# PSUM budget of the edge-scoring phase: a third buffer for the transposed differences, with the two linear-term buffers sharing one bank

A Trainium2 kernel in raw Bass, reviewed for correctness before it was run.

## The reference

~~~python
import numpy as np
import jax
import jax.numpy as jnp
def _softmax(x, axis=-1):
    return jax.nn.softmax(x, axis=axis)
def _gelu(x):
    return jax.nn.gelu(x, approximate=True)
def _silu(x):
    return jax.nn.silu(x)
def _sigmoid(x):
    return jax.nn.sigmoid(x)
def _layernorm(x, axis=-1, eps=1e-05):
    m = jnp.mean(x, axis=axis, keepdims=True)
    v = jnp.var(x, axis=axis, keepdims=True)
    return (x - m) / jnp.sqrt(v + eps)
def _scatter_add(tgt, idx, src, axis=0):
    return tgt.at[idx].add(src)
def _segment_sum(src, seg, n):
    return jax.ops.segment_sum(src, seg, n)
kernel_name = 'mk_gnn_ffn_d1_gnn_r8_1947c7'
def setup_inputs(seed: int=0):
    np.random.seed(seed)
    _w = jnp.asarray
    def _rec_inputs():
        import jax
        import jax.numpy as jnp
        _gk = jax.random.key(seed)
        x = -6.415e-05 + 1 * jax.random.normal(jax.random.fold_in(_gk, 1), (2500, 512), jnp.float32)
        src = jax.random.randint(jax.random.fold_in(_gk, 2), (40000,), 0, 2500, jnp.int32)
        dst = jax.random.randint(jax.random.fold_in(_gk, 3), (40000,), 0, 2500, jnp.int32)
        _o = jnp.argsort(dst, stable=True)
        src = src[_o]
        dst = dst[_o]
        return (x, src, dst)
    x, src, dst = _rec_inputs()
    def _L0_gnn_setup():
        import jax, jax.numpy as jnp
        import numpy as np
        N = 2500
        E = 40000
        F_IN = 512
        HEADS = 8
        D = 64
        ALPHA = 0.2
        EPS = 1e-16
        def _gat_forward(x, edge_index, W_e, W_r, a):
            src = edge_index[0]
            dst = edge_index[1]
            h_e = jnp.einsum('nf,hfd->hnd', x, W_e)
            h_r = jnp.einsum('nf,hfd->hnd', x, W_r)
            a_src, a_dst, a_dif, a_abs, a_prd = jnp.split(a, 5, axis=1)
            s_src = jnp.einsum('hnd,hd->hn', h_e, a_src)[:, src]
            s_dst = jnp.einsum('hnd,hd->hn', h_e, a_dst)[:, dst]
            hr_src = h_r[:, src]
            hr_dst = h_r[:, dst]
            diff = hr_dst - hr_src
            score = s_src + s_dst + jnp.einsum('hed,hd->he', diff, a_dif) + jnp.einsum('hed,hd->he', jnp.abs(diff), a_abs) + jnp.einsum('hed,hd->he', hr_src * hr_dst, a_prd)
            alpha = jax.nn.leaky_relu(score, negative_slope=ALPHA)
            alpha_t = alpha.T
            m = jax.ops.segment_max(alpha_t, src, num_segments=N)
            ex = jnp.exp(alpha_t - m[src])
            denom = jax.ops.segment_sum(ex, src, num_segments=N)[src]
            att = ex / (denom + EPS)
            msg = att[:, :, None] * jnp.transpose(h_e[:, dst], (1, 0, 2))
            out = jax.ops.segment_sum(msg, src, num_segments=N)
            return out.reshape(N, HEADS * D)
        key = jax.random.key(seed)
        k1, k2, k3, k4, k5 = jax.random.split(key, 5)
        x = jax.random.normal(k1, (N, F_IN), dtype=jnp.float32)
        edge_index = jax.random.randint(k2, (2, E), 0, N, dtype=jnp.int64)
        s_w = np.sqrt(2.0 / (F_IN + D))
        W_e = jax.random.normal(k3, (HEADS, F_IN, D), dtype=jnp.float32) * s_w
        W_r = jax.random.normal(k4, (HEADS, F_IN, D), dtype=jnp.float32) * s_w
        s_a = np.sqrt(2.0 / (1 + 5 * D))
        a = jax.random.normal(k5, (HEADS, 5 * D), dtype=jnp.float32) * s_a
        return {'x': x, 'edge_index': edge_index, 'W_e': W_e, 'W_r': W_r, 'a': a}
    _L0_gnn_all = _L0_gnn_setup()
    _L0_gnn_in = {k: v for k, v in _L0_gnn_all.items() if k in ('W_e', 'W_r', 'a')}
    del _L0_gnn_all
    def _L0_ffn_setup():
        import jax, jax.numpy as jnp
        import numpy as np
        B, L, D, H, E, K = (8, 1024, 512, 256, 8, 2)
        SCALE = 0.02
        key = jax.random.key(seed)
        ks = jax.random.split(key, 6)
        return {'x': jax.random.normal(ks[0], (B, L, D), dtype=jnp.float32), 'Wg': jax.random.normal(ks[1], (D, E), dtype=jnp.float32) * SCALE, 'W1': jax.random.normal(ks[2], (E, D, H), dtype=jnp.float32) * SCALE, 'b1': jax.random.normal(ks[3], (E, H), dtype=jnp.float32) * SCALE, 'W2': jax.random.normal(ks[4], (E, H, D), dtype=jnp.float32) * SCALE, 'b2': jax.random.normal(ks[5], (E, D), dtype=jnp.float32) * SCALE}
    _L0_ffn_all = _L0_ffn_setup()
    _L0_ffn_in = {k: v for k, v in _L0_ffn_all.items() if k in ('Wg', 'W1', 'b1', 'W2', 'b2')}
    del _L0_ffn_all
    return {'x': x, 'src': src, 'dst': dst, 'L0_gnn_W_e': _L0_gnn_in['W_e'], 'L0_gnn_W_r': _L0_gnn_in['W_r'], 'L0_gnn_a': _L0_gnn_in['a'], 'L0_ffn_Wg': _L0_ffn_in['Wg'], 'L0_ffn_W1': _L0_ffn_in['W1'], 'L0_ffn_b1': _L0_ffn_in['b1'], 'L0_ffn_W2': _L0_ffn_in['W2'], 'L0_ffn_b2': _L0_ffn_in['b2']}
def reference(x, src, dst, L0_gnn_W_e, L0_gnn_W_r, L0_gnn_a, L0_ffn_Wg, L0_ffn_W1, L0_ffn_b1, L0_ffn_W2, L0_ffn_b2):
    import jax
    import jax.numpy as jnp
    def _L0_gnn_ref(x, edge_index, W_e, W_r, a):
        import jax, jax.numpy as jnp
        import numpy as np
        N = 2500
        E = 40000
        F_IN = 512
        HEADS = 8
        D = 64
        ALPHA = 0.2
        EPS = 1e-16
        def _gat_forward(x, edge_index, W_e, W_r, a):
            src = edge_index[0]
            dst = edge_index[1]
            h_e = jnp.einsum('nf,hfd->hnd', x, W_e)
            h_r = jnp.einsum('nf,hfd->hnd', x, W_r)
            a_src, a_dst, a_dif, a_abs, a_prd = jnp.split(a, 5, axis=1)
            s_src = jnp.einsum('hnd,hd->hn', h_e, a_src)[:, src]
            s_dst = jnp.einsum('hnd,hd->hn', h_e, a_dst)[:, dst]
            hr_src = h_r[:, src]
            hr_dst = h_r[:, dst]
            diff = hr_dst - hr_src
            score = s_src + s_dst + jnp.einsum('hed,hd->he', diff, a_dif) + jnp.einsum('hed,hd->he', jnp.abs(diff), a_abs) + jnp.einsum('hed,hd->he', hr_src * hr_dst, a_prd)
            alpha = jax.nn.leaky_relu(score, negative_slope=ALPHA)
            alpha_t = alpha.T
            m = jax.ops.segment_max(alpha_t, src, num_segments=N)
            ex = jnp.exp(alpha_t - m[src])
            denom = jax.ops.segment_sum(ex, src, num_segments=N)[src]
            att = ex / (denom + EPS)
            msg = att[:, :, None] * jnp.transpose(h_e[:, dst], (1, 0, 2))
            out = jax.ops.segment_sum(msg, src, num_segments=N)
            return out.reshape(N, HEADS * D)
        return _gat_forward(x, edge_index, W_e, W_r, a)
    def _L0_ffn_ref(x, Wg, W1, b1, W2, b2):
        import jax, jax.numpy as jnp
        import numpy as np
        B, L, D, H, E, K = (8, 1024, 512, 256, 8, 2)
        SCALE = 0.02
        b, l, d = x.shape
        xt = x.reshape(-1, d)
        T = xt.shape[0]
        gate = jax.nn.softmax(xt @ Wg, axis=-1)
        topv, topi = jax.lax.top_k(gate, K)
        topv = topv / (jnp.sum(topv, axis=-1, keepdims=True) + 1e-06)
        scores = jnp.zeros((T, E), dtype=xt.dtype).at[jnp.arange(T)[:, None], topi].set(topv)
        out = jnp.zeros_like(xt)
        for e in range(E):
            h = jax.nn.gelu(xt @ W1[e] + b1[e], approximate=False)
            ye = h @ W2[e] + b2[e]
            out = out + ye * scores[:, e:e + 1]
        return out.reshape(b, l, d)
    edge_index = jnp.stack([src, dst])
    x = x + _L0_gnn_ref(_layernorm(x, axis=-1), edge_index, L0_gnn_W_e, L0_gnn_W_r, L0_gnn_a)
    x = x + _L0_ffn_ref(_layernorm(x, axis=-1)[None], L0_ffn_Wg, L0_ffn_W1, L0_ffn_b1, L0_ffn_W2, L0_ffn_b2)[0]
    return x
_drawn_inputs = setup_inputs
def setup_inputs(seed=0):
    import zlib
    import numpy as np
    out = dict(_drawn_inputs(seed))
    spreads = {}
    factors = {'L0_ffn_b1': 25.5, 'L0_ffn_b2': 4.487}
    for name, (base, spread) in spreads.items():
        noise = np.random.default_rng([zlib.crc32(name.encode()), seed]).standard_normal(out[name].shape)
        drawn = base * np.exp(spread * noise) if base else spread * noise
        out[name] = jnp.asarray(drawn.astype(out[name].dtype))
    for name, factor in factors.items():
        out[name] = (out[name] * factor).astype(out[name].dtype)
    return out
~~~

## The kernel before

This version passed the check below.

Parts that the change does not touch are left out, as marked.

~~~python
from contextlib import ExitStack
import concourse.bass as bass
from concourse import mybir
F32 = mybir.dt.float32
BF16 = mybir.dt.bfloat16
I32 = mybir.dt.int32
U32 = mybir.dt.uint32
U16 = mybir.dt.uint16
ALU = mybir.AluOpType
ACT = mybir.ActivationFunctionType
AX_X = mybir.AxisListType.X
P = 128
N = 2500
F = 512
NB = -(-N // P)
TAIL = N - (NB - 1) * P
HEADS = 8
D = F // HEADS
CH = F // P
E = 40000
EROWS = 80
EC = E // EROWS
Q = 336
GT = 4
G = Q // GT
STRIPS = 14
TG = G // STRIPS
SQ = Q // STRIPS
L = SQ * P
LC = GT * P
TW = F + HEADS
RADIX = 4096
PAD = RADIX - 1
TOP = (NB * P - 1) * RADIX + PAD
SLOPE = 0.2
EPS = 1e-5
BIG = 1.0e30
EXPERTS = 8
HID = 256
HCH = HID // P
NT = (2 * N + EXPERTS * (P - 1)) // P
STAT_LAG = 4
STAT_PARTS = (slice(0, 4), slice(4, 12), slice(12, NB))
RING, FLAT, LRING, SOON = 5, 3, 4, 1
ORDER = [(tg, st) for tg in range(TG) for st in range(STRIPS)]
KEY_TURNS = ((16, "r", 0), (16, "e", 2), (18, "r", 0), (18, "e", 3))
assert EROWS * EC == E and Q * P >= E + (NB - 1) * (P - 1) and STRIPS * TG == G and EROWS <= 96 and EC <= F
AHEAD = 6
HOME = GT * TW + F
WIDE_AT = (GT - 1) * TW
ROWS_ROOM = 2 * CH * LC * 2 + (RING - FLAT) * HOME
ROOM = NB * 3 * F // 2
SLOTS = 2
HW = D + 1
def message_tile(n):
    return (G - 1 - n) * GT
def bcast(ap, axis, n):
    ap = ap.unsqueeze(axis)
    shape = list(ap.shape)
    shape[axis] = n
    return ap.to_broadcast(shape)
class Space:
    def __init__(self, nc, ctx):
        self.nc, self.ctx = nc, ctx
    def sb(self, name, shape, dt=F32):
        return self.ctx.enter_context(self.nc.sbuf_tensor(name, shape, dt))
    def ps(self, name, shape, dt=F32):
        return self.ctx.enter_context(self.nc.psum_tensor(name, shape, dt))
class Chain:
    def __init__(self, sem):
        self.sem, self.count = sem, 0
    def on(self, eng):
        def link(ins):
            self.mark(ins)
            eng.wait_ge(self.sem, self.count)
        return link
    def mark(self, ins):
        self.count += 1
        ins.then_inc(self.sem, 1)
def settle_roots(dve, link, mv, var, root, rstd, shift):
    link(dve.reciprocal(rstd, root))
    link(dve.tensor_tensor(rstd, rstd, var, ALU.mult))
    link(dve.tensor_tensor(root, rstd, root, ALU.add))
    link(dve.tensor_scalar(root, root, 0.5, None, ALU.mult))
    link(dve.reciprocal(rstd, root))
    return dve.scalar_tensor_tensor(shift, mv, -1.0, rstd, ALU.mult, ALU.mult)
def project_and_sort(nc, k, sem, x, src, dst, we, wr, a, table_d, both_d, he_d, local_d):
    x_sb, hrs = k["x_sb"], k["hrs"]
    XB, SB, XT, AR = 6, 6, 4, 4
    with ExitStack() as ctx:
        s = Space(nc, ctx)
        part_of = lambda n: k["rows"][:, n * CH * F:(n + 1) * CH * F]
        w_e = part_of(0).rearrange("p (c f) -> p c f", c=CH)
        w_r = part_of(1).rearrange("p (c f) -> p c f", c=CH)
        a_all = s.sb("a_all", [P, HEADS, 4 * D])
        prod = part_of(2).rearrange("p (c h d) -> p c h d", c=CH, h=HEADS)
        lin = s.sb("lin", [P, CH, 2 * HEADS])
        dif = s.sb("dif", [P, CH, HEADS])
        st = s.sb("st", [P, NB, 6])
        mv = s.sb("mv", [P, NB, 2])
# ... lines 101 to 136 left out
        part_b = key[0][:, :].bitcast(I32)[:, 0:Q]
        t_ps = s.ps("t_ps", [P, 2, F])
        r_ps = s.ps("r_ps", [P, 2, F])
        e_ps = s.ps("e_ps", [P, 2, F])
        l_ps = s.ps("l_ps", [P, F])
        k_ps = s.ps("k_ps", [P, F])
        xin = [sem(f"x_in{c}") for c in range(5)]
        wrin, wein, ain = sem("w_r_in"), sem("w_e_in"), sem("a_in")
# ... lines 145 to 246 left out
        def on_scalar(act):
# ... lines 248 to 260 left out
            def normalise(b):
# ... lines 262 to 264 left out
                act.activation(xn[:, b % 2, :], x_sb[:, b, :], ACT.Identity, bias=move[:, b:b + 1],
                               scale=rstd[:, b:b + 1]).then_inc(xn_ready, 1)
            def turned(b):
                act.wait_ge(tp, b + 1)
                if b >= XT:
# ... lines 270 to 302 left out
            normalise(1)
            turned(0)
            for t in range(14, NB):
                tally(t)
            for b in range(NB):
# ... lines 308 to 313 left out
                if b + 1 < NB:
                    turned(b + 1)
                keep_rows(b)
                if b >= 1:
# ... lines 318 to 561 left out
            link(dve.tensor_copy(whole_b.rearrange("e (p c) -> e p c", c=CH),
                                 k_ps[:, :].rearrange("e (c p) -> e p c", c=CH)[:, 0:G, :]))
            link(dve.tensor_scalar(part_b, whole_b, PAD, None, ALU.bitwise_and))
            link(dve.tensor_scalar(pad_b, part_b, float(PAD), None, ALU.is_equal))
            link(dve.scalar_tensor_tensor(k["target"][:, :], pad_b, float(-PAD), part_b, ALU.mult, ALU.add))
            dve.nop().then_inc(extracted, 1)
            link(dve.tensor_copy(whole, turn_in[:, :]))
            link(dve.tensor_scalar(part, whole, PAD, None, ALU.bitwise_and))
            link(dve.tensor_scalar(is_pad, part, float(PAD), None, ALU.is_equal))
            link(dve.tensor_scalar(part, whole, 12, P - 1, ALU.logical_shift_right, ALU.bitwise_and))
            dve.wait_ge(xn_ready, NB)
            link(dve.scalar_tensor_tensor(k["local_rows"][:, :], is_pad, float(P), part, ALU.mult, ALU.add))
            dve.nop().then_inc(extracted, 1)
            link(dve.tensor_scalar(part, whole, 12, None, ALU.logical_shift_right))
            link(dve.scalar_tensor_tensor(segment[:, :], part, 2.0, is_pad, ALU.mult, ALU.add))
            dve.nop().then_inc(key_out, 1)
            mark(dve.tensor_tensor(k["runs"][:, 1:F], segment[:, 1:F], segment[:, 0:F - 1], ALU.is_equal))
            split_lins()
            link(dve.tensor_scalar(k["tile_block_i"][:, :], whole_b, 19, None, ALU.logical_shift_right))
            link(dve.tensor_scalar(part_b, whole_b, 12, P - 1, ALU.logical_shift_right, ALU.bitwise_and))
            link(dve.scalar_tensor_tensor(k["local"][:, :], pad_b, float(P), part_b, ALU.mult, ALU.add))
            dve.wait_ge(key_turned, 6)
            link(dve.tensor_tensor(k["runs"][:, 0:1], segment[:, 0:1], k_ps[:, 0:1], ALU.is_equal))
            link(dve.memset(k["runs"][0:1, 0:1], 0.0))
            dve.wait_ge(k["dve_chain"].sem, k["dve_chain"].count)
            dve.nop().then_inc(extracted, 1)
        return dict(sync=on_sync, gpsimd=on_gpsimd, scalar=on_scalar, tensor=on_tensor, vector=on_vector)
def score_edges(nc, k, sem, a, table_d, both_d, local_d, he_d, early_d):
    PICK_AT, LEAD_AT = 2, 2 + TG + 1
    hrs, lins, att = k["hrs"], k["lins"], k["att"]
    raw, heads, cin = k["raw_a"], k["heads"], k["cin"]
    with ExitStack() as ctx:
        s = Space(nc, ctx)
        half = 2 * CH * LC
        ab, uv = (k["rows"][:, n * half:(n + 1) * half].rearrange("p (r c j) -> p r c j", r=2, c=CH) for n in range(2))
        gd_more = k["rows"][:, 2 * half:].rearrange("p (r w) -> p r w", w=HOME)
        home_of = lambda n: k["gd"][:, n % RING, :] if n % RING < FLAT else gd_more[:, n % RING - FLAT, :]
        rows_of = lambda n: home_of(n)[:, 0:GT * TW].rearrange("p (t w) -> p t w", w=TW)
        spread = k["spread"]
        hot = s.sb("hot_t", [P, 2, LC], BF16)
        home = k["x_sb"][:, :, :].rearrange("p b f -> p (b f)")[:, FLAT * HOME:]
        first = home[:, 0:LC]
        lin_sum = s.sb("lin_sum", [P, GT, HEADS])
        extra = s.sb("extra", [P, 2, GT, CH, 16, 2])
        spare = extra[0:1, :, :, :, :, :].rearrange("p r t c s h -> p (r t c s h)")
        hm = spare[:, 0:4 * P].rearrange("p (n c h s) -> p n c h s", n=4, c=CH, h=2)
        run = spare[:, 4 * P:6 * P].rearrange("p (n c h s) -> p n c h s", n=2, c=CH, h=2)
        al = s.sb("al", [P, L])
        pen = s.sb("pen", [P, L + 1], BF16)
        lead = s.sb("lead", [P, L], BF16)
        fw = s.sb("fw", [P, L])
        fpart = s.sb("fpart", [P, TG])
        ends = s.sb("ends", [P, 4])
        carry = s.sb("carry", [P, 2])
        gs_ps = s.ps("gs_ps", [P, 3, F])
        d_ps = s.ps("d_ps", [P, 2, LC])
        sc_ps = s.ps("sc_ps", [P, LC])
        lin_ps = s.ps("lin_ps", [P, 2, F])
        lin_row = lin_ps[:, 0, :]
        picked = sem("runs_picked")
        got, locs = k["rows_in"], k["locals_in"]
        lin_summed = sem("lin_summed")
        hots, gathered, dready, dturned = sem("hot_ready"), sem("src_rows"), sem("diff_ready"), sem("diff_turned")
        abr, ur, vr, red, extras = sem("abs_ready"), sem("u_ready"), sem("v_ready"), sem("reduced"), sem("extras_ready")
        kept = sem("strip_kept")
        early_out = [sem(f"early_out{j}") for j in range(RING)]
        ask, rows_up, cols_down = sem("carry_ask"), sem("carry_rows"), sem("carry_cols")
        shift_done, exped, att_turned, att_kept = sem("max_subtracted"), sem("exped"), sem("att_turned"), sem("att_kept")
        k.update(att_turned=att_turned, att_kept=att_kept)
        order = ORDER
        use = lambda n, t: GT * n + t + min(max(n - PICK_AT + 1, 0), TG + 1)
        def on_sync(sp):
            def keep_early(n):
                tg, st = order[n]
                lo = (st * TG + tg) * P
                sp.wait_ge(got[n % RING], 16 * GT * (n // RING + 1))
                sp.dma_start(early_d[lo:lo + P, :], home_of(n)[:, GT * TW:]).then_inc(early_out[n % RING], 16)
            for n in range(LRING, G):
                tg, st = order[n]
                sp.wait_ge(hots, n - LRING + 1)
                sp.dma_start(spread[:, n % LRING, :], local_d[st * TG + tg, :].partition_broadcast(P)).then_inc(locs[n % LRING], 16)
                keep_early(n - LRING)
            for n in range(G - LRING, G):
                keep_early(n)
            sp.wait_ge(dturned, CH * G)
            sp.wait_ge(extras, G)
            sp.wait_ge(red, G)
            for j in range(RING):
                sp.wait_ge(early_out[j], 16 * len(range(j, G, RING)))
            for n in range(AHEAD):
                lo = message_tile(n) // GT * P
                sp.dma_start(k["msg_rows"][:, n, (GT - 1) * F:], early_d[lo:lo + P, :]).then_inc(k["msg_row_loaded"][n], 16)
        def on_gpsimd(pool):
            for n in range(SOON, G):
                tg, st = order[n]
                r = n % RING
                if n >= RING:
                    pool.wait_ge(dturned, CH * (n - RING) + CH)
                    pool.wait_ge(extras, n - RING + 1)
                    pool.wait_ge(early_out[r], 16 * (n // RING))
                q = (st * TG + tg) * GT
                for t in range(GT):
                    wide = t == GT - 1
                    pool.indirect_dma_start(home_of(n)[:, t * TW:HOME if wide else (t + 1) * TW], None, both_d if wide else table_d,
                                            bass.IndirectOffsetOnAxis(ap=k["target"][:, q + t:q + t + 1], axis=0)).then_inc(got[r], 16)
            for j in range(FLAT, RING):
                pool.wait_ge(early_out[j], 16 * len(range(j, G, RING)))
            pool.wait_ge(dturned, CH * G)
            pool.wait_ge(extras, G)
            pool.wait_ge(red, G)
            for n in range(AHEAD):
                q = message_tile(n)
                for t in range(GT - 1):
                    pool.indirect_dma_start(k["msg_rows"][:, n, t * F:(t + 1) * F], None, he_d,
                                            bass.IndirectOffsetOnAxis(ap=k["target"][:, q + t:q + t + 1], axis=0)).then_inc(k["msg_rows_in"][n], 16)
        def on_vector(dve):
            link = k["dve_chain"].on(dve)
            mark = k["dve_chain"].mark
            def one_hot(n):
                dve.wait_ge(locs[n % LRING], 16 * (n // LRING + 1))
                dve.tensor_scalar(hot[:, n % 2, :], spread[:, n % LRING, :], k["line"][:, :], None, ALU.is_equal).then_inc(hots, 1)
            def subtract(n, t):
                if t == 0:
                    dve.wait_ge(got[n % RING], 16 * GT * (n // RING + 1))
                dve.wait_ge(gathered, GT * n + t + 1)
                row = rows_of(n)[:, t, 0:F]
                dve.tensor_tensor(row, row, gs_ps[:, use(n, t) % 3, :], ALU.subtract).then_inc(dready, 1)
            def times(n, c):
                dve.wait_ge(ur, CH * n + c + 1)
                dve.tensor_tensor(uv[:, n % 2, c, :], uv[:, n % 2, c, :], ab[:, n % 2, c, :], ALU.mult).then_inc(vr, 1)
            def sum_lin(n):
                dve.tensor_reduce(lin_sum[:, :, :], lin_ps[:, n % 2, 0:GT * 3 * HEADS].rearrange("p (t i h) -> p t h i", t=GT, i=3),
                                  AX_X, ALU.add).then_inc(lin_summed, 1)
            def add_lin(n):
                tg, st = order[n]
                if tg >= 2 and st == 0:
                    dve.wait_ge(red, STRIPS * (tg - 1))
                dve.wait_ge(lin_summed, n + 1)
                dve.tensor_tensor(extra[:, tg % 2, :, :, st, :], lin_sum[:, :, :].rearrange("p t (c h) -> p t c h", c=CH),
                                  rows_of(n)[:, :, F:TW].rearrange("p t (c h) -> p t c h", c=CH), ALU.add).then_inc(extras, 1)
            def penalties(t):
                n = t + PICK_AT
                width = LC if t < TG else 1
                dve.wait_ge(picked, t + 1)
                dve.tensor_scalar(pen[:, t * LC:t * LC + width], gs_ps[:, (use(n, 0) - 1) % 3, 0:width], -1.0, BIG,
                                  ALU.add, ALU.mult).then_inc(dready, 1)
            def lead_penalties(tg):
                lo, hi = tg * LC, (tg + 1) * LC
                if tg == 0:
                    dve.wait_ge(dready, use(TG + PICK_AT, 0))
                    mark(dve.memset(lead[:, 0:1], 0.0))
                    link(dve.tensor_tensor_scan(lead[:, 1:hi], pen[:, 1:hi], pen[:, 1:hi], 0.0, ALU.min, ALU.min))
                else:
                    link(dve.tensor_tensor_scan(lead[:, lo:hi], pen[:, lo:hi], pen[:, lo:hi], lead[:, lo - 1:lo], ALU.min, ALU.min))
                if tg == TG - 1:
                    mark(dve.tensor_tensor(ends[:, 0:1], lead[:, L - 1:L], pen[:, 0:1], ALU.add))
                    link(dve.tensor_tensor(ends[:, 2:3], lead[:, L - 1:L], pen[:, L:L + 1], ALU.add))
            def strip_scores(tg, step):
                lo, hi = tg * LC, (tg + 1) * LC
                if step == 0:
                    dve.wait_ge(kept, tg + 1)
                    link(dve.scalar_tensor_tensor(al[:, lo:hi], al[:, lo:hi], SLOPE, al[:, lo:hi], ALU.mult, ALU.max))
                if step == 1:
                    before = -BIG if tg == 0 else fw[:, lo - 1:lo]
                    link(dve.tensor_tensor_scan(fw[:, lo:hi], pen[:, lo:hi], al[:, lo:hi], before, ALU.add, ALU.max))
                if step == 2:
                    link(dve.tensor_tensor(first, al[:, lo:hi], lead[:, lo:hi], ALU.add))
                if step == 3:
                    link(dve.tensor_reduce(fpart[:, tg:tg + 1], first, AX_X, ALU.max))
            one_hot(0)
            link(dve.memset(extra[:, :, :, :, :, :], 0.0))
            inside = lambda n: 0 <= n < G
            for n in range(G + 2):
                if 0 <= n - PICK_AT <= TG:
                    penalties(n - PICK_AT)
                if n < G:
                    subtract(n, 0)
                if inside(n - 2):
                    times(n - 2, 3)
                if n < G:
                    subtract(n, 1)
                if n + 1 < G:
                    one_hot(n + 1)
                if inside(n - 1):
                    times(n - 1, 0)
                if n < G:
                    subtract(n, 2)
# ... lines 749 to 770 left out
            dve.wait_ge(k["dve_chain"].sem, k["dve_chain"].count)
            mark(dve.tensor_copy(ends[:, 1:2], fw[:, L - 1:L]))
            link(dve.tensor_reduce(ends[:, 3:4], fpart[:, :], AX_X, ALU.max))
            dve.nop().then_inc(ask, 1)
            dve.wait_ge(rows_up, 1)
            link(dve.tensor_copy(hm[:, :, :, :, :].rearrange("p n c h s -> p (n c) h s"),
                                 lin_row[0:1, :].rearrange("p (x s h) -> p x h s", s=16, h=2)))
            flat = lambda t, n: t[:, n, :, :, :].rearrange("p c h s -> p (c h s)")
            mark(dve.tensor_tensor_scan(flat(run, 0), flat(hm, 0), flat(hm, 1), -BIG, ALU.add, ALU.max))
            link(dve.tensor_tensor_scan(flat(run, 1)[:, ::-1], flat(hm, 2)[:, ::-1], flat(hm, 3)[:, ::-1], -BIG,
                                        ALU.add, ALU.max))
            mark(dve.tensor_copy(cin[:, 0, :, 1:16, :].rearrange("p c s h -> p c h s"), run[:, 0, :, :, 0:15]))
            link(dve.tensor_copy(cin[:, 1, :, 0:15, :].rearrange("p c s h -> p c h s"), run[:, 1, :, :, 1:16]))
            dve.nop().then_inc(ask, 1)
            dve.wait_ge(cols_down, 1)
            mark(dve.tensor_tensor(carry[:, 0:1], pen[:, 0:1], gs_ps[:, 0, 0:1], ALU.add))
            link(dve.tensor_tensor(carry[:, 1:2], pen[:, L:L + 1], gs_ps[:, 0, 1:2], ALU.add))
            for tg in range(TG - 1, -1, -1):
                lo, hi = tg * LC, (tg + 1) * LC
                link(dve.scalar_tensor_tensor(fw[:, lo:hi], lead[:, lo:hi], carry[:, 0:1], fw[:, lo:hi], ALU.add, ALU.max))
                after = carry[:, 1:2] if tg == TG - 1 else fw[:, hi:hi + 1]
                link(dve.tensor_tensor_scan(fw[:, lo:hi][:, ::-1], pen[:, lo + 1:hi + 1][:, ::-1], fw[:, lo:hi][:, ::-1],
                                            after, ALU.add, ALU.max))
                dve.tensor_tensor(al[:, lo:hi], al[:, lo:hi], fw[:, lo:hi], ALU.subtract).then_inc(shift_done, 1)
        def on_tensor(pe):
            pe.wait_ge(k["extracted"], 3)
            def pick(t):
                n = t + PICK_AT
                i = use(n, 0) - 1
                pe.wait_ge(dready, i - 2)
                width = LC if t < TG else 1
                pe.matmul(gs_ps[:, i % 3, 0:width], k["pick"][:, t, :, :, :].rearrange("p c s h -> p (c s h)"),
                          k["runs"][:, 0:width], start=True, stop=True).then_inc(picked, 1)
            def blocks_of(n):
                tg, st = order[n]
                q = (st * TG + tg) * GT
                _, blocks = nc.values_load_multi_w_load_instructions(
                    k["tile_block_i"][0:1, q:q + GT], engines=[mybir.EngineType.PE], min_val=0, max_val=NB - 1,
                    skip_runtime_bounds_check_because="a tile's block is the upper part of a source node's number")
                return blocks
            def fetch(n, t, blk):
                pe.wait_ge(hots, n + 1)
                if use(n, t) >= 3:
                    pe.wait_ge(dready, use(n, t) - 2)
                h = hot[:, n % 2, t * P:(t + 1) * P]
                for piece in range(3):
                    pe.matmul(gs_ps[:, use(n, t) % 3, :], h, hrs[:, bass.ds(blk, 1), piece, :].rearrange("p a f -> p (a f)"),
                              start=(piece == 0), stop=(piece == 2))
                if t == 0 and n >= 2:
                    pe.wait_ge(extras, n - 1)
                pe.matmul(lin_ps[:, n % 2, t * 3 * HEADS:(t + 1) * 3 * HEADS], h,
                          lins[:, bass.ds(blk, 1), :, :].rearrange("p a i f -> p (a i f)"),
                          start=True, stop=True).then_inc(gathered, 1)
            def turn(n, c):
                pe.wait_ge(dready, use(n, GT - 1) + 1)
                if CH * n + c >= 2:
                    pe.wait_ge(abr, CH * n + c - 1)
                for t in range(GT):
                    last = pe.transpose(d_ps[:, c % 2, t * P:(t + 1) * P], rows_of(n)[:, t, c * P:(c + 1) * P],
                                        k["ident"][:, :])
                last.then_inc(dturned, 1)
            def reduce(n):
                tg, st = order[n]
                if st == 0 and tg >= 1:
                    pe.wait_ge(kept, tg)
                column = slice(30 - 2 * st, 62 - 2 * st)
                final = st == STRIPS - 1
                if final:
                    pe.wait_ge(extras, n + 1)
                    for t in range(GT):
                        pe.matmul(sc_ps[:, t * P:(t + 1) * P],
                                  extra[:, tg % 2, t, :, :, :].rearrange("p c s h -> p (c s h)"), k["ident"][:, :],
                                  start=False, stop=False, skip_group_check=True)
                for c in range(CH):
                    if n == G - 1 or c == 0:
                        pe.wait_ge(vr, CH * n + (c + 1 if n == G - 1 else CH))
                    last = pe.matmul(sc_ps[32 * c:32 * (c + 1), :], heads[:, column], uv[:, n % 2, c, :],
                                     start=(st == 0), stop=final, tile_position=(0, 32 * c), skip_group_check=True)
                last.then_inc(red, 1)
            for n in range(G + 2):
                if n < G:
                    blocks = blocks_of(n)
                if 0 <= n - PICK_AT <= TG:
                    pick(n - PICK_AT)
                for t in range(GT):
                    if n < G:
                        fetch(n, t, blocks[t])
                    if 1 <= n <= G:
                        turn(n - 1, t)
                    if t == 2 and n >= 2:
                        reduce(n - 2)
            pe.wait_ge(ask, 1)
            for c in range(4):
                last = pe.transpose(lin_row[0:1, c * P:(c + 1) * P], ends[:, c:c + 1], k["ident"][:, :])
            last.then_inc(rows_up, 1)
            pe.wait_ge(ask, 2)
            for c in range(2):
                last = pe.transpose(gs_ps[:, 0, c:c + 1], cin[:, c, :, :, :].rearrange("p c s h -> p (c s h)"), k["ident"][0:1, 0:1])
            last.then_inc(cols_down, 1)
            for n in range(TG):
                tg = TG - 1 - n
                pe.wait_ge(exped, n + 1)
                if n >= 2:
                    pe.wait_ge(att_kept, n - 1)
                for t in range(GT):
                    lo = tg * LC + t * P
                    last = pe.transpose(d_ps[:, n % 2, t * P:(t + 1) * P], al[:, lo:lo + P], k["ident"][:, :])
                last.then_inc(att_turned, 1)
        def on_scalar(act):
            act.wait_ge(k["extracted"], 3)
            def weigh(n, c):
                j = n % 2
                act.wait_ge(dturned, CH * n + c + 1)
                if n >= 2:
                    act.wait_ge(red, n - 1)
                act.activation(ab[:, j, c, :], d_ps[:, c % 2, :], ACT.Abs).then_inc(abr, 1)
                act.wait_ge(abr, CH * n + c + 1)
                act.activation(uv[:, j, c, :], ab[:, j, c, :], ACT.Identity, bias=raw[:, 0, c:c + 1],
                               scale=raw[:, 1, c:c + 1]).then_inc(ur, 1)
            def keep(tg):
                act.wait_ge(red, STRIPS * (tg + 1))
                act.copy(al[:, tg * LC:(tg + 1) * LC], sc_ps[:, :]).then_inc(kept, 1)
            for n in range(G + 1):
                if n < G:
                    for c in range(CH):
                        weigh(n, c)
                if n >= STRIPS and n % STRIPS == 0:
                    keep(n // STRIPS - 1)
            for n in range(TG):
                tg = TG - 1 - n
                act.wait_ge(shift_done, n + 1)
                act.activation(al[:, tg * LC:(tg + 1) * LC], al[:, tg * LC:(tg + 1) * LC], ACT.Exp).then_inc(exped, 1)
                if n >= 1:
                    act.wait_ge(att_turned, n)
                    act.copy(att[:, (tg + 1) * GT:(tg + 2) * GT, :, :, :].rearrange("p t c s h -> p (t c s h)"),
                             d_ps[:, (n - 1) % 2, :]).then_inc(att_kept, 1)
            act.wait_ge(att_turned, TG)
            act.copy(att[:, 0:GT, :, :, :].rearrange("p t c s h -> p (t c s h)"), d_ps[:, (TG - 1) % 2, :]).then_inc(att_kept, 1)
        return dict(sync=on_sync, gpsimd=on_gpsimd, scalar=on_scalar, tensor=on_tensor, vector=on_vector)
def sum_messages(nc, k, sem, x, he_d, early_d, wg, w1, w2):
    RING, ROWS = 4, AHEAD
    GB = 4
    x_sb, acc, att = k["x_sb"], k["acc"], k["att"]
    accs = acc.rearrange("p (b h w) -> p b h w", h=HEADS, w=HW)
    st = k["st"]
    with ExitStack() as ctx:
        s = Space(nc, ctx)
        g = k["msg_rows"].rearrange("p r (t c h d) -> p r t c h d", t=GT, c=CH, h=2)
        msg = s.sb("msg", [P, RING, GT * HEADS * HW])
        msgs = msg[:, :, :].rearrange("p r (t c h w) -> p r t c h w", t=GT, c=CH, h=2)
        halves = msg[:, :, :].rearrange("p r (t j w) -> p r t j w", t=GT, j=2)
        hot = s.sb("hot", [P, RING, GT, P])
        small = s.sb("small", [P, NB * HEADS + CH * 32 + 32 + P])
        rden = small[:, 0:NB * HEADS].rearrange("p (b h) -> p b h", h=HEADS)
        mv = s.sb("mv2", [P, NB, 2])
        var = s.sb("var2", [P, NB])
        root = s.sb("root2", [P, NB])
        through_i = s.sb("tiles_through_i", [1, P], I32)
        wg_sb = small[:, NB * HEADS:NB * HEADS + CH * 32].rearrange("p (c e) -> p c e", c=CH)
        sum_parts = small[:, NB * HEADS + CH * 32:NB * HEADS + CH * 32 + 32]
        averages = small[:, NB * HEADS + CH * 32 + 32:]
        lt = hot[:, 0:2, :, :].rearrange("p r t n -> p r (t n)")
        xt = msg[:, 0:2, 0:CH * GB * P].rearrange("p r (c n) -> p r c n", c=CH)
        m_ps = s.ps("m_ps", [P, SLOTS, 2, F])
        t_ps = s.ps("t_ps2", [P, 2, F])
        g_ps = s.ps("g_ps", [P, NB + 1, EXPERTS])
        l_ps = m_ps[:, 0, :, :]
        half_of = lambda ap: ap.rearrange("p (j h) w -> p j (h w)", j=2)
        hots, summed = sem("m_weights_then_hots"), sem("m_tiles_summed_and_one")
        made = sem("m_made")
        got = k["msg_rows_in"]
# ... lines 942 to 949 left out
        SCALED_BY_ACT = (2, 7, 11, 15)
# ... lines 951 to 957 left out
        FIRST = NB - SLOTS
# ... lines 959 to 1015 left out
        def on_scalar(act):
            def evacuate(o):
# ... lines 1018 to 1021 left out
                if o + SLOTS < NB:
                    act.wait_ge(evacuated, o + 1)
                    act.copy(sums, none[:, :].unsqueeze(2).to_broadcast([P, 2, HEADS // 2 * HW])).then_inc(freed, 1)
            def turned(b):
                act.wait_ge(tp, b + 1)
                group, t = b // GB, b % GB
# ... lines 1028 to 1050 left out
            for b in range(NB):
                turned(b)
                if b % GB == 1 and b > GB:
                    keep(b // GB - 1)
# ... lines 1055 to 1177 left out
def route(nc, k, sem, xn_d, b1, b2):
    with ExitStack() as ctx:
# ... lines 1180 to 1220 left out
        te = s.sb("te", [P, NT])
        c_ps = s.ps("c2_ps", [P, 2, 512])
        s_ps = s.ps("slots_ps", [P, 2, NT2])
        ids, counted, offsets_then_slots = sem("token_ids"), sem("tokens_counted"), sem("offsets_then_slots")
        parts_then_lanes = sem("slot_parts_then_lanes")
# ... lines 1226 to 1349 left out
def experts(nc, k, sem, xn_d, pairs_d):
    R = 4
    w1, w2, b1, b2 = k["w1_sb"], k["w2_sb"], k["b1_sb"], k["b2_sb"]
    with ExitStack() as ctx:
# ... lines 1354 to 1361 left out
        y = s.sb("y", [P, R, F])
        xt_ps = s.ps("xt3_ps", [P, 2, F])
        h_ps = s.ps("h_ps", [P, 2, 512])
        y_ps = s.ps("y_ps", [P, 2, F])
        scores = s.sb("scores", [P, NB * (EXPERTS + 1)])
        total, low_first, first_slot = s.sb("score_total", [P, NB]), s.sb("low_first", [P, 2, NB]), s.sb("first_slot", [P, NB])
# ... lines 1368 to 1371 left out
        y_out = [sem(f"y_out{j}") for j in range(R)]
        turned, up_ready, xtr, up_done, bias_ready = sem("xr_turned"), sem("up_w_ready"), sem("xt3_ready"), sem("up_done"), sem("bias_ready")
        ht_ready, down_done, y_ready = sem("hid_t_ready"), sem("down_done"), sem("y_ready")
        def expert_of(n, engine):
# ... lines 1376 to 1388 left out
        def on_gpsimd(pool):
# ... lines 1390 to 1410 left out
            def step(n, r, i):
                if not (isinstance(n, int) and n + R >= NT):
                    pool.wait_ge(turned, n + 1)
                    gather(n + R, r)
                scatter(n, r, i)
# ... lines 1416 to 1425 left out
        def on_tensor(pe):
            def turn(n, r, i):
# ... lines 1428 to 1431 left out
                for c in range(CH):
                    last = pe.transpose(xt_ps[:, j, c * P:(c + 1) * P], xr[:, r, c * P:(c + 1) * P], k["ident"][:, :])
                last.then_inc(turned, 1)
            def up(n, j):
                pe.wait_ge(xtr, n + 1)
# ... lines 1437 to 1466 left out
        def on_scalar(act):
# ... lines 1468 to 1470 left out
            def step(n, r, i):
                j = r % 2
                known = isinstance(n, int)
                if not (known and n >= NT):
# ... lines 1475 to 1477 left out
                    act.copy(up_w[:, j, :, :], w1[:, bass.ds(e, 1), :, :].rearrange("p a c h -> p (a c) h")).then_inc(up_ready, 1)
                    act.wait_ge(turned, n + 1)
                    act.copy(xt[:, j, :, :], xt_ps[:, j, :].rearrange("p (c n) -> p c n", c=CH)).then_inc(xtr, 1)
                if not (known and (n == 0 or n > NT)):
# ... lines 1482 to 1549 left out
def combine(nc, k, sem, y_out, depth, pairs_d, out):
    x_sb, high = k["x_sb"], k["high_rows"]
    G, AHEAD_BLOCKS, PAIR = 4, 6, 2
    TENSOR = (6, 10, 14, 17)
    OWN = [b for b in range(NB) if b not in TENSOR]
# ... lines 1555 to 1558 left out
    PARTS = (0, 4, 7, 11, IN_W1, 17, NB - 1)
# ... lines 1560 to 1567 left out
    DIAGS = 2 * len(TENSOR)
# ... lines 1569 to 1643 left out
def kernel_body(nc, x, src, dst, we, wr, a, wg, w1, b1, w2, b2, out):
    dram = lambda name, shape, dt: nc.dram_tensor(name, shape, dt, kind="Internal").ap()
    table_d = dram("table_d", [NB * P, TW], F32)
    both_d = dram("both_d", [NB * P, TW + F], F32)
    he_d = dram("he_d", [NB * P, F], F32)
    local_d = dram("local_d", [G, LC], BF16)
    early_d = dram("early_d", [G * P, F], F32)
    xn_d = dram("xn_d", [NB * P, F], F32)
    pairs_d = dram("pairs_d", [(2 * NB + NT) * P, F], F32)
    with ExitStack() as ctx:
        s = Space(nc, ctx)
        sem = lambda name: ctx.enter_context(nc.semaphore(name))
# ... lines 1656 to 1672 left out
        with ExitStack() as graph:
# ... lines 1674 to 1685 left out
            with ExitStack() as scoring:
# ... lines 1687 to 1698 left out
                k["gd"] = flat[:, 0:rows_end].rearrange("p (r w) -> p r w", r=FLAT)
                k["spread"] = flat[:, rows_end + LC:rows_end + LC + LRING * LC // 2].bitcast(BF16).rearrange("p (r j) -> p r j", r=LRING)
                locals_at = rows_end + LC + LRING * LC // 2
                k["local_rows"] = flat[:, locals_at:locals_at + F // 2].bitcast(BF16)
                k["not_before"] = flat[:, locals_at + F // 2:locals_at + F // 2 + Q]
# ... lines 1704 to 1737 left out
        with ExitStack() as ffn:
# ... lines 1739 to 1747 left out
            route(nc, k, sem, xn_d, b1, b2)
            k.update(share_diag=w.sb("share_diag", [P, 4, 2, P]), o_ps=w.ps("o_ps", [P, 2, F]))
            ffn_on = experts(nc, k, sem, xn_d, pairs_d)
            sum_on = combine(nc, k, sem, ffn_on["y_out"], ffn_on["depth"], pairs_d, out)
# ... lines 1752 to 1770 left out
_INS = ['x', 'src', 'dst', 'L0_gnn_W_e', 'L0_gnn_W_r', 'L0_gnn_a', 'L0_ffn_Wg', 'L0_ffn_W1', 'L0_ffn_b1', 'L0_ffn_W2', 'L0_ffn_b2']
_OUTS = [((N, F), 'float32')]
def kernel(**inputs):
# ... lines 1774 to 1779 left out
    for name in _INS:
        a = _np.ascontiguousarray(inputs[name])
        arrays[f"in_{name}_dram"] = a
        args.append(nc.dram_tensor(f"in_{name}_dram", a.shape, _mybir.dt.from_np(a.dtype), kind="ExternalInput").ap())
    for i, (shape, dtype) in enumerate(_OUTS):
        dt = _mybir.dt.from_np(_np.dtype(dtype))
        args.append(nc.dram_tensor(f"out_{i}_dram", shape, dt, kind="ExternalOutput").ap())
# ... lines 1787 to 1791 left out
~~~

## The change

The scoring phase transposes edge differences on the tensor engine into `d_ps`, and the scalar engine takes their absolute value from there. The change gives `d_ps` three rotating buffers (`TURNED = 3`), so the tensor engine can run one transpose group further ahead of the scalar engine. The eight PSUM banks were all in use, so the bank comes from `lin_ps`: each of its two halves uses only 96 of 512 columns, and both halves now sit side by side in one bank. The tail's `lin_row` scratch takes the whole of that same bank.

~~~diff
--- before.py
+++ after.py
@@ -41,8 +41,9 @@
 NT = (2 * N + EXPERTS * (P - 1)) // P
 STAT_LAG = 4
 STAT_PARTS = (slice(0, 4), slice(4, 12), slice(12, NB))
 RING, FLAT, LRING, SOON = 5, 3, 4, 1
+TURNED = 3
 ORDER = [(tg, st) for tg in range(TG) for st in range(STRIPS)]
 KEY_TURNS = ((16, "r", 0), (16, "e", 2), (18, "r", 0), (18, "e", 3))
 assert EROWS * EC == E and Q * P >= E + (NB - 1) * (P - 1) and STRIPS * TG == G and EROWS <= 96 and EC <= F
 AHEAD = 6
@@ -613,12 +614,12 @@
         fpart = s.sb("fpart", [P, TG])
         ends = s.sb("ends", [P, 4])
         carry = s.sb("carry", [P, 2])
         gs_ps = s.ps("gs_ps", [P, 3, F])
-        d_ps = s.ps("d_ps", [P, 2, LC])
+        d_ps = s.ps("d_ps", [P, TURNED, LC])
         sc_ps = s.ps("sc_ps", [P, LC])
-        lin_ps = s.ps("lin_ps", [P, 2, F])
-        lin_row = lin_ps[:, 0, :]
+        lin_row = s.ps("lin_ps", [P, F])
+        lin_ps = lin_row[:, 0:2 * GT * 3 * HEADS].rearrange("p (r w) -> p r w", r=2)
         picked = sem("runs_picked")
         got, locs = k["rows_in"], k["locals_in"]
         lin_summed = sem("lin_summed")
         hots, gathered, dready, dturned = sem("hot_ready"), sem("src_rows"), sem("diff_ready"), sem("diff_turned")
@@ -689,9 +690,9 @@
             def times(n, c):
                 dve.wait_ge(ur, CH * n + c + 1)
                 dve.tensor_tensor(uv[:, n % 2, c, :], uv[:, n % 2, c, :], ab[:, n % 2, c, :], ALU.mult).then_inc(vr, 1)
             def sum_lin(n):
-                dve.tensor_reduce(lin_sum[:, :, :], lin_ps[:, n % 2, 0:GT * 3 * HEADS].rearrange("p (t i h) -> p t h i", t=GT, i=3),
+                dve.tensor_reduce(lin_sum[:, :, :], lin_ps[:, n % 2, :].rearrange("p (t i h) -> p t h i", t=GT, i=3),
                                   AX_X, ALU.add).then_inc(lin_summed, 1)
             def add_lin(n):
                 tg, st = order[n]
                 if tg >= 2 and st == 0:
@@ -822,12 +823,13 @@
                           lins[:, bass.ds(blk, 1), :, :].rearrange("p a i f -> p (a i f)"),
                           start=True, stop=True).then_inc(gathered, 1)
             def turn(n, c):
                 pe.wait_ge(dready, use(n, GT - 1) + 1)
-                if CH * n + c >= 2:
-                    pe.wait_ge(abr, CH * n + c - 1)
+                turned = CH * n + c
+                if turned >= TURNED:
+                    pe.wait_ge(abr, turned - TURNED + 1)
                 for t in range(GT):
-                    last = pe.transpose(d_ps[:, c % 2, t * P:(t + 1) * P], rows_of(n)[:, t, c * P:(c + 1) * P],
+                    last = pe.transpose(d_ps[:, turned % TURNED, t * P:(t + 1) * P], rows_of(n)[:, t, c * P:(c + 1) * P],
                                         k["ident"][:, :])
                 last.then_inc(dturned, 1)
             def reduce(n):
                 tg, st = order[n]
@@ -882,9 +884,9 @@
                 j = n % 2
                 act.wait_ge(dturned, CH * n + c + 1)
                 if n >= 2:
                     act.wait_ge(red, n - 1)
-                act.activation(ab[:, j, c, :], d_ps[:, c % 2, :], ACT.Abs).then_inc(abr, 1)
+                act.activation(ab[:, j, c, :], d_ps[:, (CH * n + c) % TURNED, :], ACT.Abs).then_inc(abr, 1)
                 act.wait_ge(abr, CH * n + c + 1)
                 act.activation(uv[:, j, c, :], ab[:, j, c, :], ACT.Identity, bias=raw[:, 0, c:c + 1],
                                scale=raw[:, 1, c:c + 1]).then_inc(ur, 1)
             def keep(tg):
~~~

## The check

The check is the build for the chip, then a run in the instruction-level simulator with its race detector on. The run must end, and the outputs must be finite and agree with the reference within bounds. The ways it can end:

A. it passes
B. a data race: two accesses to the same memory (SBUF, PSUM or DRAM) that nothing orders, a PSUM bank conflict among them
C. a semaphore race: a wait that different increments can meet, or an increment or clear that is not ordered with a wait and can change what the wait sees
D. deadlock or hang: instructions wait on each other for ever, whether the build finds the cycle, the simulator stops, or the run times out
E. NaN or inf turns up in an output or on the way
F. wrong values: finite, but they differ from the reference by more than the check allows
G. a read of memory that was never written or still holds another tile's data, or an access out of bounds
H. the build refuses the kernel: no space, an operand or instruction that the hardware rules do not allow, or a check of the builder such as low-precision accumulation
I. the chip stops the program with an error

## The review, before the run

**PSUM space.** Before, the phase used 3 (`gs_ps`) + 2 (`d_ps`) + 1 (`sc_ps`) + 2 (`lin_ps`) = 8 banks. Now it uses 3 + 3 + 1 + 1 = 8. `LC` is 512 fp32, so each `d_ps` slot is exactly one bank. It fits.

**`d_ps` ring.** PE writes slot `turned % TURNED` and ACT reads `(CH * n + c) % TURNED`, which is the same index. Before group `i` PE waits `abr >= i - 2`. That means the Abs of group `i - 3`, the previous user of the slot, has finished. ACT waits `dturned >= i + 1`. Counts and slots agree over all 336 groups.

The tail still uses `d_ps[:, n % 2, ...]`. It starts after `exped`, which follows `shift_done`, `kept`, `red`, `vr` and every Abs. Safe.

**Looser PE.** The relaxed `abr` wait protects nothing else:
- `ab` and `uv` are held by `red >= n - 1`.
- `rows_of` is released by `dturned`, `extras` and `early_out`.
- `hot` is released through `gathered`.

A looser wait also adds no cycle.

**Shapes.** `2 * GT * 3 * HEADS` is 192, split into two halves of 96. In `sum_lin`, 96 = 4·3·8 matches `"p (t i h) -> p t h i"`. `lin_row` keeps 512 columns for its four transposes, which run after `ask`, when the linear terms are no longer in use. Safe.

**Written-bits.** Each linear matmul is `start=True, stop=True`. Its start clears bits in the whole bank but not the data, and no group accumulates there across instructions. Four such matmuls already shared a bank before. Values stay right.

**`lin_ps` bank, PE against DVE.** PE writes half `(n+1) % 2` while DVE may still have to read half `n % 2`. These were different banks and are now one. The columns are disjoint, but the Trainium skill's PSUM page says engines collide by bank and 32-partition quadrant, whatever the columns. So `sum_lin(n)` must be ordered against the linear matmuls of `n+1`.

- The `extras` wait in `fetch(n+1, 0)` is `pe.wait_ge(extras, n - 1)` with n+1 substituted, so `extras >= n`. That proves `add_lin(n-1)` is done. `lin_sum` has one buffer, so `add_lin(n-1)` must precede `sum_lin(n)`. The wait therefore says nothing about `sum_lin(n)`. It was written for reuse of the same half two trips later.
- The `dready` wait is `use(n+1, 0) - 2`. It proves only `subtract(n, 1)`, or `subtract(n, 2)` when a pick lies between.
- `hots >= n+2` proves `one_hot(n+1)`, which DVE issues right after `subtract(n, 1)`.
- `sum_lin(n)` has no wait of its own. It needs all four linear matmuls of `n`, and the wait that proves them is `gathered >= 4n + 4` in `subtract(n, 3)`. It therefore runs after `subtract(n, 3)`, later than everything PE has waited for.

Take n = 10, past the picks, where `use` adds a constant 7. `fetch(11, 0)` has index 51 and waits `dready >= 49`, so indices up to 48 = `subtract(10, 1)` are done. Its linear matmul also waits `extras >= 10`, which is `add_lin(9)`. DVE still has `subtract(10, 2)`, `subtract(10, 3)` and `sum_lin(10)` ahead. PE's write to the bank is unordered with that read. The same holds for t = 1 and t = 2, whose waits reach only `subtract(10, 2)` and `subtract(10, 3)`.

Nothing in the other direction orders the pair either, and it recurs on almost every trip. The earlier layout padded each 96-column half to a full bank. `h_ps` is padded the same way, to 512 columns for 256 hidden values.

This shared bank deserves the least trust. A pass would need a detector that compares only bytes, or only actual overlap in time when the overlap never falls. Ordering `sum_lin(n)` before the first linear matmul of `n+1`, for example by waiting on `lin_summed`, would close it.

Chances: A 21%, B 71%, C 1%, D 1%, E 1%, F 2%, G 1%, H 1%, I 1%.

Forecast: B.

## The result

The version failed with a data race.

~~~text
PsumBankConflict: PSUM bank conflict (core 0): DVE READ(lin_ps) and the earlier PE WRITE(lin_ps) both use PSUM bank 7, partitions 0-31, and nothing orders them: the earlier instruction is PE instruction #421 and engine DVE is only synchronized with PE instructions through #417. Two engines may not access one 2048-byte PSUM bank within the same 32-partition quadrant at the same time, reads included and whether or not their bytes overlap (here partitions 0-127 on PE and 0-127 on DVE): the bank is one single-ported RAM per partition and the hardware does not arbitrate. On trn2 the NEFF runs to completion and NRT reports TRAINIUM_NC_ERROR_TYPE_PSUM_COLLISION (NRT_EXEC_COMPLETED_WITH_ERR, code 1004), a colliding read can return corrupted data and a colliding Activation or DVE write is mostly dropped; measured for every pairing of a PE write, an Activation read or write and a DVE read or write in one block, clean across quadrants and across banks. Order the two with a semaphore wait, or put them on different banks. (neuron-cc's scheduler fences such pairs, in a pass concourse does not run; Tile serializes the accesses to each PSUM bank.)
Prior Instruction I-8124 :  PE Matmult out=[dt.float32@lin_ps_set+96:[[512, 128], [1, 24]]] in=[dt.bfloat16@lins_set:R[PE_tmp_8122][[480, 128], [1, 24]], dt.bfloat16@hot_t_set+512:[[1024, 128], [1, 128]]] start_tensor_calc=True stop_tensor_calc=True tile_size=(128, 128) tile_position=(0, 0)  update:S[src_rows]++1
Current Instruction I-28160 : DVE TensorReduce out=[dt.float32@lin_sum_set:[[32, 128], [1, 32]]] in=[dt.float32@lin_ps_set:[[512, 128], [24, 4], [1, 8], [8, 3]]] op=AluOpType.add axis=AxisListType.X  update:S[lin_summed]++1
~~~

## The repair

A later version passed the same check. Against the failing version:

~~~diff
--- before.py
+++ after.py
@@ -612,22 +612,22 @@
         lead = s.sb("lead", [P, L], BF16)
         fw = s.sb("fw", [P, L])
         fpart = s.sb("fpart", [P, TG])
         ends = s.sb("ends", [P, 4])
         carry = s.sb("carry", [P, 2])
         gs_ps = s.ps("gs_ps", [P, 3, F])
         d_ps = s.ps("d_ps", [P, TURNED, LC])
         sc_ps = s.ps("sc_ps", [P, LC])
         lin_row = s.ps("lin_ps", [P, F])
-        lin_ps = lin_row[:, 0:2 * GT * 3 * HEADS].rearrange("p (r w) -> p r w", r=2)
+        lin_ps = lin_row[:, 0:GT * 3 * HEADS]
         picked = sem("runs_picked")
         got, locs = k["rows_in"], k["locals_in"]
-        lin_summed = sem("lin_summed")
+        lin_made, lin_summed = sem("lin_made"), sem("lin_summed")
         hots, gathered, dready, dturned = sem("hot_ready"), sem("src_rows"), sem("diff_ready"), sem("diff_turned")
         abr, ur, vr, red, extras = sem("abs_ready"), sem("u_ready"), sem("v_ready"), sem("reduced"), sem("extras_ready")
         kept = sem("strip_kept")
         early_out = [sem(f"early_out{j}") for j in range(RING)]
         ask, rows_up, cols_down = sem("carry_ask"), sem("carry_rows"), sem("carry_cols")
         shift_done, exped, att_turned, att_kept = sem("max_subtracted"), sem("exped"), sem("att_turned"), sem("att_kept")
         k.update(att_turned=att_turned, att_kept=att_kept)
         order = ORDER
         use = lambda n, t: GT * n + t + min(max(n - PICK_AT + 1, 0), TG + 1)
@@ -685,19 +685,20 @@
                 if t == 0:
                     dve.wait_ge(got[n % RING], 16 * GT * (n // RING + 1))
                 dve.wait_ge(gathered, GT * n + t + 1)
                 row = rows_of(n)[:, t, 0:F]
                 dve.tensor_tensor(row, row, gs_ps[:, use(n, t) % 3, :], ALU.subtract).then_inc(dready, 1)
             def times(n, c):
                 dve.wait_ge(ur, CH * n + c + 1)
                 dve.tensor_tensor(uv[:, n % 2, c, :], uv[:, n % 2, c, :], ab[:, n % 2, c, :], ALU.mult).then_inc(vr, 1)
             def sum_lin(n):
-                dve.tensor_reduce(lin_sum[:, :, :], lin_ps[:, n % 2, :].rearrange("p (t i h) -> p t h i", t=GT, i=3),
+                dve.wait_ge(lin_made, n + 1)
+                dve.tensor_reduce(lin_sum[:, :, :], lin_ps.rearrange("p (t i h) -> p t h i", t=GT, i=3),
                                   AX_X, ALU.add).then_inc(lin_summed, 1)
             def add_lin(n):
                 tg, st = order[n]
                 if tg >= 2 and st == 0:
                     dve.wait_ge(red, STRIPS * (tg - 1))
                 dve.wait_ge(lin_summed, n + 1)
                 dve.tensor_tensor(extra[:, tg % 2, :, :, st, :], lin_sum[:, :, :].rearrange("p t (c h) -> p t c h", c=CH),
                                   rows_of(n)[:, :, F:TW].rearrange("p t (c h) -> p t c h", c=CH), ALU.add).then_inc(extras, 1)
             def penalties(t):
@@ -809,25 +810,29 @@
                     k["tile_block_i"][0:1, q:q + GT], engines=[mybir.EngineType.PE], min_val=0, max_val=NB - 1,
                     skip_runtime_bounds_check_because="a tile's block is the upper part of a source node's number")
                 return blocks
             def fetch(n, t, blk):
                 pe.wait_ge(hots, n + 1)
                 if use(n, t) >= 3:
                     pe.wait_ge(dready, use(n, t) - 2)
                 h = hot[:, n % 2, t * P:(t + 1) * P]
                 for piece in range(3):
-                    pe.matmul(gs_ps[:, use(n, t) % 3, :], h, hrs[:, bass.ds(blk, 1), piece, :].rearrange("p a f -> p (a f)"),
-                              start=(piece == 0), stop=(piece == 2))
-                if t == 0 and n >= 2:
-                    pe.wait_ge(extras, n - 1)
-                pe.matmul(lin_ps[:, n % 2, t * 3 * HEADS:(t + 1) * 3 * HEADS], h,
-                          lins[:, bass.ds(blk, 1), :, :].rearrange("p a i f -> p (a i f)"),
-                          start=True, stop=True).then_inc(gathered, 1)
+                    last = pe.matmul(gs_ps[:, use(n, t) % 3, :], h, hrs[:, bass.ds(blk, 1), piece, :].rearrange("p a f -> p (a f)"),
+                                     start=(piece == 0), stop=(piece == 2))
+                last.then_inc(gathered, 1)
+            def fetch_lin(n, t, blk):
+                if t == 0 and n >= 1:
+                    pe.wait_ge(lin_summed, n)
+                last = pe.matmul(lin_ps[:, t * 3 * HEADS:(t + 1) * 3 * HEADS], hot[:, n % 2, t * P:(t + 1) * P],
+                                 lins[:, bass.ds(blk, 1), :, :].rearrange("p a i f -> p (a i f)"),
+                                 start=True, stop=True)
+                if t == GT - 1:
+                    last.then_inc(lin_made, 1)
             def turn(n, c):
                 pe.wait_ge(dready, use(n, GT - 1) + 1)
                 turned = CH * n + c
                 if turned >= TURNED:
                     pe.wait_ge(abr, turned - TURNED + 1)
                 for t in range(GT):
                     last = pe.transpose(d_ps[:, turned % TURNED, t * P:(t + 1) * P], rows_of(n)[:, t, c * P:(c + 1) * P],
                                         k["ident"][:, :])
                 last.then_inc(dturned, 1)
@@ -851,18 +856,22 @@
                 last.then_inc(red, 1)
             for n in range(G + 2):
                 if n < G:
                     blocks = blocks_of(n)
                 if 0 <= n - PICK_AT <= TG:
                     pick(n - PICK_AT)
                 for t in range(GT):
                     if n < G:
                         fetch(n, t, blocks[t])
+                        if t == 1:
+                            fetch_lin(n, 0, blocks[0])
+                        if t >= 1:
+                            fetch_lin(n, t, blocks[t])
                     if 1 <= n <= G:
                         turn(n - 1, t)
                     if t == 2 and n >= 2:
                         reduce(n - 2)
             pe.wait_ge(ask, 1)
             for c in range(4):
                 last = pe.transpose(lin_row[0:1, c * P:(c + 1) * P], ends[:, c:c + 1], k["ident"][:, :])
             last.then_inc(rows_up, 1)
             pe.wait_ge(ask, 2)
~~~

## Which parts matter

Each of these was run through the same check:

- only the part of the repair at lines 621 to 624 (from `lin_ps = lin_row[:, 0:2 * GT * 3 * HEADS].rearrange("p (r w) -> p r w"`) of the failing version: was refused by the build ("IndexError: too many indices for AP: access pattern is 2-dimensional, but 3 were indexed /   line 1728, in kernel_body: @block.tensor /   line 1731, in _: score_on["tensor"](pe)")
- the repair without its part at lines 694 to 694 (from `dve.tensor_reduce(lin_sum[:, :, :], lin_ps[:, n % 2, :].rearrange("p (`) of the failing version: was refused by the build ("IndexError: too many indices for AP: access pattern is 2-dimensional, but 3 were indexed /   line 1741, in kernel_body: @block.vector /   line 1744, in _: score_on["vector"](dve)")
- the repair without its part at lines 860 to 860 (from `if 1 <= n <= G:`) of the failing version: deadlocked ("DeadlockException: Deadlock detected! / simulate(): machine quiescent with 17 timeline(s) still parked — deadlock: /   core 0 I-152: parked on SemWait { wait: SyncWait { sync_type: semaphore, id: 175, ant_name: Some("hot_ready"), wait_mode: sem_ge_imm, wait_value: Some(3), wait_reg: None }, receive_overhead_ns: 0 }")

## Why

**The fault.** The change put both halves of the linear terms in one bank:

`lin_row = s.ps("lin_ps", [P, F])`
`lin_ps = lin_row[:, 0:2 * GT * 3 * HEADS].rearrange("p (r w) -> p r w", r=2)`

Half 0 is columns 0 to 95 and half 1 is columns 96 to 191. Before, each half had its own bank, so PE could fill one while DVE read the other. The `extras` wait on this buffer was kept, but it protects reuse of the same half two trips later.

**The message, counted out.** PE wrote `lin_ps_set+96`, 24 columns, with `hot_t_set+512`. That is half 1, t = 0, an odd trip. DVE read from offset 0, which is half 0, an even trip. DVE is synchronized through #417 and the write is #421, a gap of four.

In trip 0 there is no pick and no `turn`. After the linear matmul of `fetch(0, 3)`, PE therefore goes to the three `gs_ps` matmuls of `fetch(1, 0)` and then its linear matmul. If #417 is the one of `fetch(0, 3)`, these are #418 to #421. This assumes that `blocks_of(1)` and the waits add no numbers between. On any later trip the four transposes of `turn(n - 1, 3)` would also lie between. The pair is therefore `sum_lin(0)` against the first linear matmul of trip 1.

What PE has waited for at #421:
- `hots` >= 2, which is `one_hot(1)`.
- `dready` >= `use(1, 0) - 2` = 2, which is `subtract(0, 1)`.
- No `extras` wait, because that one needs `n >= 2`.

None of these covers `sum_lin(0)`. On its side DVE is synchronized with PE no further than #417, by this count the linear matmul of `fetch(0, 3)`, which `gathered` proves. Neither order is forced.

From trip 2 on the `extras` wait exists, but it proves only `add_lin(n - 2)` to the writer of trip n. By the waits printed, the pair stays unordered on later trips too. The tool reported only the first.

**The repair.** The line that removes the race is the wait in `fetch_lin`: `pe.wait_ge(lin_summed, n)` at t == 0, n >= 1. No linear matmul of trip n can start before `sum_lin(n - 1)` is done. With that, one 96-column buffer is enough, so `lin_ps` becomes two-dimensional.

`gathered` moves to the last `gs_ps` matmul, so `subtract(n, 3)`'s wait no longer covers the last linear matmul of the trip, `fetch_lin(n, 3)`. The new `lin_made`, waited for in `sum_lin`, takes over the read-after-write order. Both directions are now ordered by semaphores. This cures the fault and does not just quiet the checker.

**What the part runs decide.** The declaration alone, and the repair without its `tensor_reduce` part, were refused by the build, since three indices meet a two-dimensional AP. They show that the shape change must be made everywhere, and nothing about the ordering.

Without the `fetch_lin` calls nothing increments `lin_made`, so this is a missing increment and not a cycle. The printed waiter wants `hot_ready` at 3. In DVE's order that increment is `one_hot(2)`, in trip 1 after `subtract(1, 1)`. The waits without a source are those on `lin_made`, and DVE meets the first of them in `sum_lin(0)`. DVE would thus be held there, before `one_hot(2)`, and the waiter for DVE. The engine of I-152 is not stated.

**Not part of it.** The `TURNED` ring of `d_ps` is unchanged in the version that passed.

**Not settled.** No run isolates the `lin_summed` wait. A smaller repair to try would keep the two halves and replace the `extras` wait in `fetch` by `if t == 0 and n >= 1: pe.wait_ge(lin_summed, n)` (not run). No run shows whether moving the linear matmuls behind `fetch(n, 1)` is needed for correctness.

## On a chip

Yes, if the two accesses overlap in time, which nothing prevents. The Trainium skill's PSUM page reports that a PE write and a VectorE read in one bank and quadrant raise `PSUM_COLLISION` even on disjoint columns, with status 1004, and that colliding readers mostly get wrong data. No run on a chip is shown for this kernel.

## The review in hindsight

The forecast was right, and so was the cause. The step that decided it was to ask what each PE wait proves about the reader: "The wait therefore says nothing about `sum_lin(n)`. It was written for reuse of the same half two trips later."

The placing of the reader, "It therefore runs after `subtract(n, 3)`", was worked out from `gathered` although the call itself stands in lines left out. The sync point of the message, four PE instructions before the write, agrees with it.

There is one small gap. The numbers were worked for n = 10, while the pair reported is trip 0 against trip 1. There the `extras` wait is not even issued, because of `if t == 0 and n >= 2`. Trying the first trip would have shown the plainest case. One remaining doubt, whether the checker compares bytes or banks, is closed by the message: "reads included and whether or not their bytes overlap".

## What to carry to other kernels

When PSUM buffers are packed together to free a bank, padding that looked wasted may have been what kept two engines apart. The Trainium skill's PSUM page gives the unit of conflict as bank and 32-partition quadrant, so disjoint columns do not help. For each pair of neighbours now in one bank, look for a wait that orders one engine's access to this buffer against the other engine's access to the next one. A wait meant for reuse of the same buffer two trips later does not do it, and the first trips, where guarded waits are skipped, should be tried too.
